# Pacing the indirect gathers: edge-count waits in the message stage, and a wider set of landing semaphores in the attention stage

A Trainium2 kernel in raw Bass, reviewed for correctness before it was run.

## The reference

~~~python
import numpy as np
import jax
import jax.numpy as jnp
def _softmax(x, axis=-1):
    return jax.nn.softmax(x, axis=axis)
def _gelu(x):
    return jax.nn.gelu(x, approximate=True)
def _silu(x):
    return jax.nn.silu(x)
def _sigmoid(x):
    return jax.nn.sigmoid(x)
def _layernorm(x, axis=-1, eps=1e-05):
    m = jnp.mean(x, axis=axis, keepdims=True)
    v = jnp.var(x, axis=axis, keepdims=True)
    return (x - m) / jnp.sqrt(v + eps)
def _scatter_add(tgt, idx, src, axis=0):
    return tgt.at[idx].add(src)
def _segment_sum(src, seg, n):
    return jax.ops.segment_sum(src, seg, n)
kernel_name = 'mk_gnn_resnorm_d2_gnn_r8_ce1a88'
def setup_inputs(seed: int=0):
    np.random.seed(seed)
    _w = jnp.asarray
    def _rec_inputs():
        import jax
        import jax.numpy as jnp
        _gk = jax.random.key(seed)
        x = -0.0003713 + 1 * jax.random.normal(jax.random.fold_in(_gk, 1), (6250, 256), jnp.float32)
        _s = jax.random.randint(jax.random.fold_in(_gk, 2), (100000,), 0, 6250, jnp.int32)
        _d = jax.random.randint(jax.random.fold_in(_gk, 3), (100000,), 0, 6250, jnp.int32)
        _loop = jnp.arange(6250, dtype=jnp.int32)
        src = jnp.concatenate([_s, _d, _loop])
        dst = jnp.concatenate([_d, _s, _loop])
        _o = jnp.argsort(dst, stable=True)
        src = src[_o]
        dst = dst[_o]
        edge_attr_128 = -0.000128692 + 0.999872 * jax.random.normal(jax.random.fold_in(_gk, 12), (206250, 128), jnp.float32)
        edge_attr_64 = -5.3897e-05 + 0.999841 * jax.random.normal(jax.random.fold_in(_gk, 13), (206250, 64), jnp.float32)
        return (x, src, dst, edge_attr_128, edge_attr_64)
    x, src, dst, edge_attr_128, edge_attr_64 = _rec_inputs()
    def _L0_gnn_setup():
        import jax, jax.numpy as jnp
        import numpy as np
        N_NODES = 6250
        N_EDGES = 50000
        D_NODE = 256
        D_EDGE = 64
        LN_EPS = 1e-06
        def _layer_norm(x, scale, bias):
            mu = jnp.mean(x, axis=-1, keepdims=True)
            var = jnp.mean(jnp.square(x - mu), axis=-1, keepdims=True)
            return (x - mu) * jax.lax.rsqrt(var + LN_EPS) * scale + bias
        def _glorot(key, shape):
            fan_in, fan_out = shape
            std = jnp.sqrt(2.0 / (fan_in + fan_out))
            return std * jax.random.normal(key, shape, dtype=jnp.float32)
        def _relu_mlp_skip(x, Ws, bs):
            n = len(Ws)
            for i, (W, b) in enumerate(zip(Ws, bs)):
                y = x @ W + b
                if i < n - 1:
                    y = jax.nn.relu(y)
                x = x + y if y.shape[-1] == x.shape[-1] else y
            return x
        key = jax.random.key(seed)
        ks = jax.random.split(key, 10)
        inp = {'nodes': jax.random.normal(ks[0], (N_NODES, D_NODE), dtype=jnp.float32), 'edges': jax.random.normal(ks[1], (N_EDGES, D_EDGE), dtype=jnp.float32), 'senders': jax.random.randint(ks[2], (N_EDGES,), 0, N_NODES, dtype=jnp.int32), 'receivers': jax.random.randint(ks[3], (N_EDGES,), 0, N_NODES, dtype=jnp.int32), 'W_message': _glorot(ks[4], (D_NODE + D_EDGE, D_NODE)), 'mlp_W0': _glorot(ks[5], (D_NODE, D_NODE)), 'mlp_b0': jnp.zeros((D_NODE,), jnp.float32), 'mlp_W1': _glorot(ks[6], (D_NODE, D_NODE)), 'mlp_b1': jnp.zeros((D_NODE,), jnp.float32), 'mlp_W2': _glorot(ks[7], (D_NODE, D_NODE)), 'mlp_b2': jnp.zeros((D_NODE,), jnp.float32), 'ln_aggr_scale': jnp.ones((D_NODE,), jnp.float32), 'ln_aggr_bias': jnp.zeros((D_NODE,), jnp.float32), 'ln_out_scale': jnp.ones((D_NODE,), jnp.float32), 'ln_out_bias': jnp.zeros((D_NODE,), jnp.float32)}
        return inp
    _L0_gnn_all = _L0_gnn_setup()
    _L0_gnn_in = {k: v for k, v in _L0_gnn_all.items() if k in ('W_message', 'mlp_W0', 'mlp_b0', 'mlp_W1', 'mlp_b1', 'mlp_W2', 'mlp_b2', 'ln_aggr_scale', 'ln_aggr_bias', 'ln_out_scale', 'ln_out_bias')}
    del _L0_gnn_all
    def _L1_gnn_setup():
        import jax, jax.numpy as jnp
        import numpy as np
        SLOPE = 0.2
        N_NODES = 1250
        N_EDGES = 40000
        D_NODE = 256
        D_EDGE = 128
        D_HID = 256
        key = jax.random.key(seed)
        ks = jax.random.split(key, 10)
        node_features = jax.random.normal(ks[0], (N_NODES, D_NODE), dtype=jnp.float32)
        edge_features = jax.random.normal(ks[1], (N_EDGES, D_EDGE), dtype=jnp.float32)
        edge_index = jax.random.randint(ks[2], (2, N_EDGES), 0, N_NODES, dtype=jnp.int64)
        def lin(k, fan_in, fan_out):
            lim = 1.0 / np.sqrt(fan_in)
            kw, kb = jax.random.split(k)
            W = jax.random.uniform(kw, (fan_in, fan_out), minval=-lim, maxval=lim, dtype=jnp.float32)
            b = jax.random.uniform(kb, (fan_out,), minval=-lim, maxval=lim, dtype=jnp.float32)
            return (W, b)
        w_W, w_b = lin(ks[3], D_NODE, D_HID)
        ew_W, ew_b = lin(ks[4], D_EDGE, D_HID)
        a_W, a_b = lin(ks[5], 3 * D_HID, 1)
        return {'node_features': node_features, 'edge_features': edge_features, 'edge_index': edge_index, 'w_W': w_W, 'w_b': w_b, 'ew_W': ew_W, 'ew_b': ew_b, 'a_W': a_W, 'a_b': a_b}
    _L1_gnn_all = _L1_gnn_setup()
    _L1_gnn_in = {k: v for k, v in _L1_gnn_all.items() if k in ('w_W', 'w_b', 'ew_W', 'ew_b', 'a_W', 'a_b')}
    del _L1_gnn_all
    return {'x': x, 'src': src, 'dst': dst, 'edge_attr_128': edge_attr_128, 'edge_attr_64': edge_attr_64, 'L0_gnn_W_message': _L0_gnn_in['W_message'], 'L0_gnn_mlp_W0': _L0_gnn_in['mlp_W0'], 'L0_gnn_mlp_b0': _L0_gnn_in['mlp_b0'], 'L0_gnn_mlp_W1': _L0_gnn_in['mlp_W1'], 'L0_gnn_mlp_b1': _L0_gnn_in['mlp_b1'], 'L0_gnn_mlp_W2': _L0_gnn_in['mlp_W2'], 'L0_gnn_mlp_b2': _L0_gnn_in['mlp_b2'], 'L0_gnn_ln_aggr_scale': _L0_gnn_in['ln_aggr_scale'], 'L0_gnn_ln_aggr_bias': _L0_gnn_in['ln_aggr_bias'], 'L0_gnn_ln_out_scale': _L0_gnn_in['ln_out_scale'], 'L0_gnn_ln_out_bias': _L0_gnn_in['ln_out_bias'], 'L1_gnn_w_W': _L1_gnn_in['w_W'], 'L1_gnn_w_b': _L1_gnn_in['w_b'], 'L1_gnn_ew_W': _L1_gnn_in['ew_W'], 'L1_gnn_ew_b': _L1_gnn_in['ew_b'], 'L1_gnn_a_W': _L1_gnn_in['a_W'], 'L1_gnn_a_b': _L1_gnn_in['a_b']}
def reference(x, src, dst, edge_attr_128, edge_attr_64, L0_gnn_W_message, L0_gnn_mlp_W0, L0_gnn_mlp_b0, L0_gnn_mlp_W1, L0_gnn_mlp_b1, L0_gnn_mlp_W2, L0_gnn_mlp_b2, L0_gnn_ln_aggr_scale, L0_gnn_ln_aggr_bias, L0_gnn_ln_out_scale, L0_gnn_ln_out_bias, L1_gnn_w_W, L1_gnn_w_b, L1_gnn_ew_W, L1_gnn_ew_b, L1_gnn_a_W, L1_gnn_a_b):
    import jax
    import jax.numpy as jnp
    def _L0_gnn_ref(nodes, edges, senders, receivers, W_message, mlp_W0, mlp_b0, mlp_W1, mlp_b1, mlp_W2, mlp_b2, ln_aggr_scale, ln_aggr_bias, ln_out_scale, ln_out_bias):
        import jax, jax.numpy as jnp
        import numpy as np
        N_NODES = 6250
        N_EDGES = 50000
        D_NODE = 256
        D_EDGE = 64
        LN_EPS = 1e-06
        def _layer_norm(x, scale, bias):
            mu = jnp.mean(x, axis=-1, keepdims=True)
            var = jnp.mean(jnp.square(x - mu), axis=-1, keepdims=True)
            return (x - mu) * jax.lax.rsqrt(var + LN_EPS) * scale + bias
        def _glorot(key, shape):
            fan_in, fan_out = shape
            std = jnp.sqrt(2.0 / (fan_in + fan_out))
            return std * jax.random.normal(key, shape, dtype=jnp.float32)
        def _relu_mlp_skip(x, Ws, bs):
            n = len(Ws)
            for i, (W, b) in enumerate(zip(Ws, bs)):
                y = x @ W + b
                if i < n - 1:
                    y = jax.nn.relu(y)
                x = x + y if y.shape[-1] == x.shape[-1] else y
            return x
        total_nodes = nodes.shape[0]
        sender_features = nodes[senders]
        msg_in = jnp.concatenate([sender_features, edges], axis=-1)
        messages = msg_in @ W_message
        agg = jax.ops.segment_sum(messages, receivers, num_segments=total_nodes)
        h = _layer_norm(jax.nn.relu(agg) + nodes, ln_aggr_scale, ln_aggr_bias)
        nodes_out = _relu_mlp_skip(h, [mlp_W0, mlp_W1, mlp_W2], [mlp_b0, mlp_b1, mlp_b2])
        nodes_new = _layer_norm(nodes + nodes_out, ln_out_scale, ln_out_bias)
        return nodes_new
    def _L1_gnn_ref(node_features, edge_features, edge_index, w_W, w_b, ew_W, ew_b, a_W, a_b):
        import jax, jax.numpy as jnp
        import numpy as np
        SLOPE = 0.2
        N_NODES = 1250
        N_EDGES = 40000
        D_NODE = 256
        D_EDGE = 128
        D_HID = 256
        N = node_features.shape[0]
        lrelu = lambda x: jax.nn.leaky_relu(x, negative_slope=SLOPE)
        h = lrelu(node_features @ w_W + w_b)
        edge_h = lrelu(edge_features @ ew_W + ew_b)
        tgt = edge_index[0]
        nbr = edge_index[1]
        h_i = h[tgt]
        h_j = h[nbr]
        e_ij = jnp.concatenate([h_i, h_j, edge_h], axis=-1) @ a_W + a_b
        seg_max = jax.ops.segment_max(e_ij, tgt, num_segments=N)
        ex = jnp.exp(e_ij - seg_max[tgt])
        seg_sum = jax.ops.segment_sum(ex, tgt, num_segments=N)
        alpha = ex / seg_sum[tgt]
        msg = alpha * h_j
        out = jax.ops.segment_sum(msg, tgt, num_segments=N)
        return lrelu(out)
    edge_index = jnp.stack([src, dst])
    x = _layernorm(x + _L0_gnn_ref(x, edge_attr_64, src, dst, L0_gnn_W_message, L0_gnn_mlp_W0, L0_gnn_mlp_b0, L0_gnn_mlp_W1, L0_gnn_mlp_b1, L0_gnn_mlp_W2, L0_gnn_mlp_b2, L0_gnn_ln_aggr_scale, L0_gnn_ln_aggr_bias, L0_gnn_ln_out_scale, L0_gnn_ln_out_bias), axis=-1)
    x = _layernorm(x + _L1_gnn_ref(x, edge_attr_128, edge_index, L1_gnn_w_W, L1_gnn_w_b, L1_gnn_ew_W, L1_gnn_ew_b, L1_gnn_a_W, L1_gnn_a_b), axis=-1)
    return x
_drawn_inputs = setup_inputs
def setup_inputs(seed=0):
    import zlib
    import numpy as np
    out = dict(_drawn_inputs(seed))
    spreads = {'L0_gnn_mlp_b0': (0.0, 0.276),
     'L0_gnn_mlp_b1': (0.0, 0.342),
     'L0_gnn_mlp_b2': (0.0, 0.336),
     'L0_gnn_ln_aggr_scale': (1.0, 0.2),
     'L0_gnn_ln_aggr_bias': (0.0, 0.1),
     'L0_gnn_ln_out_scale': (1.0, 0.2),
     'L0_gnn_ln_out_bias': (0.0, 0.1)}
    factors = {'edge_attr_128': 6.929, 'L1_gnn_ew_W': 7.481, 'L1_gnn_ew_b': 37.354, 'L1_gnn_a_W': 5.187}
    for name, (base, spread) in spreads.items():
        noise = np.random.default_rng([zlib.crc32(name.encode()), seed]).standard_normal(out[name].shape)
        drawn = base * np.exp(spread * noise) if base else spread * noise
        out[name] = jnp.asarray(drawn.astype(out[name].dtype))
    for name, factor in factors.items():
        out[name] = (out[name] * factor).astype(out[name].dtype)
    return out
~~~

## The kernel before

This version passed the check below.

Parts that the change does not touch are left out, as marked.

~~~python
from contextlib import ExitStack
import concourse.bass as bass
from concourse import mybir
ALU = mybir.AluOpType
ACT = mybir.ActivationFunctionType
F32 = mybir.dt.float32
BF16 = mybir.dt.bfloat16
I32 = mybir.dt.int32
U32 = mybir.dt.uint32
U16 = mybir.dt.uint16
AX = mybir.AxisListType
P = 128
GROUPS = (7, 7, 7, 7, 6)
TURN = len(GROUPS)
CH = sum(GROUPS)
TOFF = tuple(sum(GROUPS[:u]) for u in range(TURN))
L = 16
U = 2
TILES = L * U
EB = 4
SUMS = (5, 5, 5, 4, 4, 4, 4, 4)
HR = 4
SA = sum(SUMS)
NB_SUMS = len(SUMS)
SLOPE = 0.2
LN_EPS = 1e-6
RES_EPS = 1e-5
MASKED = -1e38
WHOLE = 12582912.0
LOWEST = -1e37
# ... lines 31 to 39 left out
def build(nc, a, n_nodes, n_edges):
    z = sizes(n_nodes, n_edges)
    NT, NB, GP, RT, EP, NPM, NCH = (z[n] for n in ("tiles", "blocks", "gp", "rec_tiles", "passes", "most_passes", "chunks"))
    USED, NTA = z["used"], z["sum_tiles"]
    NH = NB + 1
    D = a["x"].shape[1]
    DE0 = a["edge64"].shape[2]
    W0 = D + DE0
    KC = D // P
    HW = D + 2
    NS = NT // L
    NCK = z["block_chunks"]
    LAST_ROWS = n_nodes - (NB - 1) * P
    RC = -(-(RT + P) // P)
    SPAN = RC * P * P
    DUMP = RT * P
    FAR = 4096.0
    DST = 1 << (NB * P - 1).bit_length()
    NBP = NB + NB % 2
# ... lines 59 to 61 left out
    EIGHT = 8
    assert NB < EIGHT * EIGHT and NS <= P
    AT_ONCE = P // (2 * EIGHT)
    PIECE = 512 // (AT_ONCE * EIGHT)
    PIECE_TILES = PIECE * L
    PIECES = [(g, min(PIECE, NS - g)) for g in range(0, NS, PIECE)]
    CELL_BANKS = 7
    nodetab = nc.dram_tensor("nodetab", [NH * P, HW], F32, kind="Internal").ap()
    C = -(-(NPM + 1) // P)
    tab_rows = nc.dram_tensor("tab_rows", [3, C * P], I32, kind="Internal").ap()
    base_rows = nc.dram_tensor("base_rows", [P, C * 2], BF16, kind="Internal").ap()
    x1_rows = nc.dram_tensor("x1_rows", [NH * P, D], F32, kind="Internal").ap()
    recs = nc.dram_tensor("recs", [2 * SPAN, 1], F32, kind="Internal").ap()
    with ExitStack() as top:
        def sb(name, shape, dt=F32, ctx=top):
            return ctx.enter_context(nc.sbuf_tensor(name, shape, dt))
        def sem(name, ctx=top):
            return ctx.enter_context(nc.semaphore(name))
# ... lines 80 to 85 left out
        def stage_sem(name):
            return nc.alloc_semaphore(name=name)
        pairs = [top.enter_context(nc.psum_tensor(f"bank{i}", [P, 1024], F32)) for i in range(4)]
# ... lines 89 to 151 left out
        with ExitStack() as ctx:
# ... lines 153 to 246 left out
            W_LOADS = 1 + 3 + 6 + 1 + KC * 5 + 1 + 3
# ... lines 248 to 285 left out
            @block.gpsimd
            def _(pool):
                nc.gpsimd.iota(iota_i[:], pattern=[[1, P]], base=0, channel_multiplier=0).then_inc(iota_done, 1)
                nc.gpsimd.iota(lane_i[:], pattern=[[1, 1]], base=0, channel_multiplier=1).then_inc(iota_done, 1)
# ... lines 290 to 296 left out
                nc.gpsimd.memset(cells[:], 0.0).then_inc(cleared, 1)
                pool.wait_ge(cand_ready, 1)
                nc.gpsimd.partition_all_reduce(best[:].rearrange("p a b -> p (a b)"), cand[:].rearrange("p a b -> p (a b)"),
                                               P, bass.bass_isa.ReduceOp.max).then_inc(best_ready, 1)
            @block.tensor
            def _(pe):
                for j, (g0, many) in enumerate(PIECES):
# ... lines 304 to 314 left out
                    ins.then_inc(counted, 1)
                pe.wait_ge(kept, len(PIECES))
                for c in range(2 * EIGHT):
                    ins = nc.tensor.matmul(banks[7][:, 0:NS], to_block[:, c, :], cells[:, :, c], start=(c == 0), stop=(c == 2 * EIGHT - 1))
# ... lines 319 to 343 left out
            def _(dve):
# ... lines 345 to 497 left out
                link(v.tensor_copy(cnt[:, 0:NB], cnt_i[:, 0:NB]))
                link(v.tensor_scalar(cnt[:, 0:NB], cnt[:, 0:NB], 1.0 / CH, (CH - 1) / (2.0 * CH), ALU.mult, ALU.add))
                link(v.tensor_scalar(cnt[:, 0:NB], cnt[:, 0:NB], WHOLE, None, ALU.add))
                link(v.tensor_scalar(cnt[:, 0:NB], cnt[:, 0:NB], -WHOLE, 1.0, ALU.add, ALU.max))
                link(v.tensor_tensor_scan(cum[:, 0:NB], cnt[:, 0:NB], zrow[:, 0:NB], 0.0, ALU.add, ALU.add))
                link(v.tensor_tensor(diag[:, 0:NB], ident[:, 0:NB], cum[:, 0:NB], ALU.mult))
                link(v.tensor_reduce(end_col[:], diag[:, 0:NB], AX.X, ALU.add))
                v.tensor_scalar(past[:], gnum_c[:, 0:NCK + 1], end_col[:, 0:1], None, ALU.is_ge).then_inc(counts_ready, 1)
                link(v.tensor_tensor(first[:, 0:NB], cum[:, 0:NB], cnt[:, 0:NB], ALU.subtract))
                link(v.scalar_tensor_tensor(first[:, 0:NB], first[:, 0:NB], float(CH), iota_h[:, 0:NB], ALU.mult, ALU.add))
                link(v.tensor_tensor(diag[:, 0:NB], first[:, 0:NB], pick[:], ALU.mult))
                link(v.tensor_reduce(start_p[:], diag[:, 0:NB], AX.X, ALU.add))
# ... lines 510 to 521 left out
                link(v.tensor_scalar(q_end[:], q_end[:], 7, None, ALU.logical_shift_right))
                link(v.tensor_scalar(most[:], q_end[:], 1.0, None, ALU.max))
                link(v.memset(has[:], 0.0))
                link(v.tensor_tensor_scan(q_cum[:], most[:], has[:], 0.0, ALU.add, ALU.add))
# ... lines 526 to 532 left out
                link(v.tensor_copy(block_c[:], banks[2][:, 0:NCK + 1]))
                link(v.tensor_scalar(c_turns[:, 0:1], cum[:, NB - 1:NB], 2.0, None, ALU.max))
                link(v.tensor_scalar(c_turns[:, 1:2], cum[:, NB - 1:NB], 2.0, -1.0, ALU.max, ALU.add))
                link(v.tensor_copy(c_block[:], block_c[:]))
                link(v.scalar_tensor_tensor(c_tile[:], gnum_c[:, 0:NCK + 1], float(CH), block_c[:], ALU.mult, ALU.add))
                link(v.memset(c_go[:, 0:1], 0.0))
                link(v.tensor_tensor(c_go[:, 1:NCK + 1], block_c[:, 1:NCK + 1], block_c[:, 0:NCK], ALU.is_equal))
# ... lines 540 to 542 left out
        with ExitStack() as ctx:
            rows = sb("rows", [P, SA, W0], F32, ctx)
            hot = [sb(f"hot{u}", [P, max(SUMS), P], F32, ctx) for u in range(HR)]
            picked = [sb(f"picked{j}", [P, max(SUMS)], I32, ctx) for j in range(NB_SUMS)]
            rel = sb("rel", [P, SA], F32, ctx)
            base_cur = sb("base_cur", [P, 1], F32, ctx)
            go = sb("go", [P, 1], F32, ctx)
            feats = sb("feats", [P, 2 * EB * P], F32, ctx)
            unused = sb("unused", [P, EB, D + 2], BF16, ctx)
            r_cur = sb("r_cur", [P, TILES], F32, ctx)
            fold = sb("fold", [P, U, L // 2, NBP], BF16, ctx)
# ... lines 554 to 556 left out
            HALF = (NBP + L) // 2
            half = sb("half", [P, TILES, HALF], BF16, ctx)
            assert HALF % 2 == 1
            few = sb("few", [P, TILES, HALF // 2 + 1], BF16, ctx)
            hb = sb("hb", [P, TILES, NBP], BF16, ctx)
# ... lines 562 to 586 left out
            p_cur = sb("p_cur", [P, 1], F32, ctx)
            dve_done = sem("dve_done2", ctx)
            f_in = [sem(f"f_in{k}", ctx) for k in range(2)]
            x_in = [sem(f"x_in{j}", ctx) for j in range(NB_SUMS)]
            e_in = [sem(f"e_in{j}", ctx) for j in range(NB_SUMS)]
            o = {n: sem(n, ctx) for n in (
                "y_ready", "logit_ready", "hb_ready", "tri_ready", "tri_kept", "paired", "looked", "halved", "ranked",
                "slot_ready", "tagged_ready", "sorted", "rows_ready", "at_ready", "summed", "hot_ready",
                "picked_ready", "tot_ready", "base_ready", "rel_ready", "go_ready", "keys_ready", "folded", "packed", "turned", "parts_ready", "seeded", "primed")}
            rows_out = sem("rows_out", ctx)
            nx = {n: sem("n_" + n, ctx) for n in (
                "x", "s", "sps", "st", "agg", "h0", "h0ps", "h0t", "y0", "y1", "y2", "lift0", "lift1",
                "res0", "res1", "res2", "back", "x1", "x1ps", "x1t", "hid", "tab", "tab_out", "x1_out", "dve", "p", "var", "std", "root")}
            block = ctx.enter_context(nc.Block())
            TR, ND, YT = banks[7][:, 0:(KC + 1) * P], banks[7][:, 0:D], banks[7][:, D:2 * D]
            TRI = banks[4][:, 0:N2]
            LOGITS = (banks[0], banks[1], banks[2], banks[3], banks[6])
            RING = [b for many in (5, 4, 5, 4, 5, 4, 5) for b in range(many)]
            assert len(RING) == TILES
            SINCE = [next(n for n in range(1, TILES + 1) if RING[(kk - n) % TILES] == RING[kk]) for kk in range(TILES)]
            def logits_of(kk):
                return LOGITS[RING[kk % TILES]][:, 0:D + 2]
            SORT, TURNED, S_PS = banks[4][:, 0:3 * N2], banks[4][0:N2, 3 * N2:3 * N2 + P], banks[5][:, 0:W0]
            assert 3 * N2 + P <= 512
            Y0, LOG0, SUM0 = 2 * EB, max(n - kk for kk, n in enumerate(SINCE)), NB_SUMS
            STARTS = [sum(SUMS[:j]) for j in range(NB_SUMS)]
            BATCH = [j for j, n in enumerate(SUMS) for _ in range(n)]
            FIRST, LAST = 3, 30
            SUM_AT = [FIRST + s * (LAST - FIRST + 1) // SA for s in range(SA)]
            def count_of(eng):
                return eng.value_load(passes[0:1, 0:1], min_val=EP, max_val=NPM - 1)
            def block_at(eng, p):
                return eng.value_load(block_i[:, bass.ds(p, 1)], min_val=0, max_val=NB)
            def tile_at(eng, p):
                return eng.value_load(tile_i[:, bass.ds(p, 1)], min_val=0, max_val=USED)
            def edges_at(eng, p):
                return eng.value_load(edges_i[:, bass.ds(p, 1)], min_val=0, max_val=EP + 1)
            @block.sync
            def _(sp):
                def load_x(p):
                    sp.wait_ge(nx["x1"], p)
                    d = block_at(sp, p)
                    sp.dma_start(x_blk[:], a["x"][bass.ds(d * P, P), :]).then_inc(nx["x"], 16)
                n = count_of(sp)
                with passes_of(sp, 0, n) as p:
                    e = edges_at(sp, p)
                    t0 = tile_at(sp, p)
                    for c in range(TILES // EB):
                        sp.wait_ge(o["y_ready"], p * TILES + (c * EB - EB + Y0))
                        sp.dma_start(feats[:, c % 2 * EB * P:(c % 2 + 1) * EB * P],
                                     a["edge128"][:, bass.ds(e * (TILES * P) + c * EB * P, EB * P)]).then_inc(f_in[c % 2], 16)
                        j, at = c, STARTS[c]
                        sp.wait_ge(o["summed"], p * NB_SUMS + (j + 1))
                        sp.dma_start(rows[:, at:at + SUMS[j], D:W0], a["edge64"][:, bass.ds(t0 + at, SUMS[j]), :]).then_inc(e_in[j], 16)
                        if c == 0:
                            load_x(p)
                load_x(n)
                wait_alone(sp, (nx["tab_out"], n * 16 + 16))
            @block.gpsimd
            def _(pool):
                p_ = nc.gpsimd
                def write(p, u):
                    wait_alone(pool, (o["rows_ready"], p * U + (u + 1)), (o["at_ready"], p * U + (u + 1)), (rows_out, p * (U * 16) + u * 16))
                    pool.indirect_dma_start(out=recs, out_offset=bass.IndirectOffsetOnAxis(ap=at_now[u][0:N2, :].bitcast(U32), axis=0),
                                            in_=out_rows[u][0:N2, :], in_offset=None).then_inc(rows_out, 16)
                def gathers(p, *batches):
                    for j in batches:
                        wait_alone(pool, (o["picked_ready"], p * NB_SUMS + (j + 1)), (o["summed"], p * NB_SUMS + (j + 1)))
                        for s in range(SUMS[j]):
                            pool.indirect_dma_start(
                                out=rows[:, STARTS[j] + s, 0:D], out_offset=None, in_=a["x"],
                                in_offset=bass.IndirectOffsetOnAxis(ap=picked[j][:, s:s + 1].bitcast(U32), axis=0),
                            ).then_inc(x_in[j], 16)
                for u in range(U):
                    p_.memset(out_rows[u][:], 0.0).then_inc(o["rows_ready"], 1)
                n = count_of(pool)
                with passes_of(pool, 0, n) as p:
                    gathers(p, 0)
                    write(p, 0)
                    gathers(p, 1, 2)
                    write(p, 1)
                    gathers(p, 3, 4, 5, 6, 7)
                for m in range(2):
                    for u in range(U):
                        write(n + m, u)
                pool.wait_ge(rows_out, n * (U * 16) + 2 * U * 16)
            @block.tensor
            def _(pe):
                mm = nc.tensor.matmul
                def edge(p, kk):
                    c = kk // EB
                    if kk % EB == 0:
                        pe.wait_ge(f_in[c % 2], p * (TILES // EB // 2 * 16) + (c // 2 + 1) * 16)
                    if kk % 2 == 0:
                        pe.wait_ge(o["seeded"], p * TILES + (kk + 2))
                    y = logits_of(kk)
                    f0 = kk % (2 * EB)
                    mm(y, feats[:, f0 * P:(f0 + 1) * P], w_edge[:], start=False, stop=True, skip_group_check=True
                       ).then_inc(o["y_ready"], 1)
                def add_rows(p, kk):
                    for s in range(SA):
                        if SUM_AT[s] != kk:
                            continue
                        j = BATCH[s]
                        if s == 0:
                            pe.wait_ge(nx["s"], p + 1)
                        if s == STARTS[j]:
                            size = SUMS[j] * 16
                            pe.wait_ge(x_in[j], p * size + size)
                            pe.wait_ge(e_in[j], p * 16 + 16)
                            pe.wait_ge(o["hot_ready"], p * NB_SUMS + (j + 1))
                        ins = mm(S_PS, hot[j % HR][:, s - STARTS[j], :], rows[:, s, :], start=(s == 0), stop=(s == SA - 1),
                                 skip_group_check=True)
                        if s == STARTS[j] + SUMS[j] - 1:
                            ins.then_inc(o["summed"], 1)
                def triangle(p):
# ... lines 703 to 798 left out
            def _(act):
                s = nc.scalar
                AHEAD = 3
                def seed(p, kk):
                    act.wait_ge(o["logit_ready"], p * TILES + (kk - SINCE[kk % TILES] + 1 + LOG0))
                    s.copy(logits_of(kk), b_edge[:]).then_inc(o["seeded"], 1)
                def keep_triangle(p):
# ... lines 806 to 815 left out
                def pick(p, j, tile):
                    if not isinstance(p, int):
                        act.wait_ge(o["summed"], p * NB_SUMS + (j + 1))
                    s.copy(picked[j][:, 0:SUMS[j]], src_i[:, bass.ds(tile + STARTS[j], SUMS[j])]).then_inc(o["picked_ready"], 1)
                SUM_KK = [SUM_AT[at] for at in STARTS]
                pick_at = {(SUM_KK[j + 1] + 2 if j + 1 < NB_SUMS else TILES - 1): j for j in range(NB_SUMS)}
# ... lines 822 to 914 left out
            def _(dve):
# ... lines 916 to 963 left out
                SLOT_TILES = TILES // 4
# ... lines 965 to 976 left out
                def split_logits(w, at):
                    wait_alone(dve, (o["logit_ready"], w * TILES + LOG0))
                    v.tensor_tensor(r_rest[:], r_cur[:], r_cur[:].bitcast(BF16)[:, 1::2], ALU.subtract).then_inc(o["parts_ready"], 1)
                    v.tensor_copy(r_all[:, bass.ds(at, TILES)], r_cur[:])
# ... lines 981 to 990 left out
                def edge(p, kk):
                    dve.wait_ge(o["y_ready"], p * TILES + (kk + 1 + Y0))
                    v.scalar_tensor_tensor(unused[:, kk % EB, :], logits_of(kk), 0.0, a_relu[:], ALU.max, ALU.mult,
                                           accum_out=r_cur[:, kk:kk + 1]).then_inc(o["logit_ready"], 1)
# ... lines 995 to 1003 left out
                def one_hot(p, j):
                    if not isinstance(p, int):
                        dve.wait_ge(o["summed"], p * NB_SUMS + (j - HR + 1 + SUM0))
                    shape = [P, SUMS[j], P]
                    at = STARTS[j]
                    v.tensor_tensor(hot[j % HR][:, 0:SUMS[j], :], iota[:].unsqueeze(1).to_broadcast(shape),
                                    rel[:, at:at + SUMS[j]].unsqueeze(2).to_broadcast(shape), ALU.is_equal).then_inc(o["hot_ready"], 1)
                def take_sums(p):
                    dve.wait_ge(o["summed"], p * NB_SUMS + (NB_SUMS + SUM0))
                    dve.wait_ge(nx["sps"], p + 1)
                    wait_alone(dve, (o["go_ready"], p + 1))
                    v.scalar_tensor_tensor(s_cur[:], s_cur[:], go[:, 0:1], S_PS, ALU.mult, ALU.add).then_inc(nx["s"], 1)
                NDV = 16
# ... lines 1017 to 1077 left out
                SUM_KK = [SUM_AT[s] for s in STARTS]
# ... lines 1079 to 1158 left out
        with ExitStack() as ctx:
# ... lines 1160 to 1185 left out
            TRI, SORT = banks[6][:, 0:NB], banks[4][0:N2, 0:P]
# ... lines 1187 to 1195 left out
            def _(dve):
                v = nc.vector
                NG_STEPS = 8
# ... lines 1199 to 1201 left out
                def group(g):
# ... lines 1203 to 1222 left out
                    step(v.tensor_tensor(tagged[:, :, 1, 0:NB], hb[:], r_all[:, bass.ds(g * L + TILES, L)].unsqueeze(2).to_broadcast(cells),
                                         ALU.mult))
                    assert count[0] == NG_STEPS
                def q_now(g):
                    return dve.value_load(q_start[0:1, bass.ds(g, 1)], min_val=0, max_val=NS * (L + 1))
# ... lines 1228 to 1261 left out
            @block.gpsimd
            def _(pool):
                p = nc.gpsimd
                def group(g):
                    lo = pool.value_load(q_start[0:1, bass.ds(g, 1)], min_val=0, max_val=NS * (L + 1))
                    p.tensor_copy(rel[:], at_rel[:, bass.ds(g, 1)]).then_inc(place_step, 1)
                    p.tensor_copy(rem[:], left[:, bass.ds(g, 1)]).then_inc(place_step, 1)
                    wait_alone(pool, (place_step, g * 2 + lo * 6 + 2))
                def again(q, g):
                    def step(n, ins):
                        ins.then_inc(place_step, 1)
                        wait_alone(pool, (place_step, g * 2 + q * 6 + (2 + n)))
                    step(1, p.tensor_scalar(any_left[:], rem[:], 0.0, None, ALU.is_gt))
                    step(2, p.tensor_tensor(at_f[:], rel[:], any_left[:], ALU.mult))
# ... lines 1276 to 1278 left out
                    step(6, p.tensor_copy(at_now[:], at_f[:]))
                    wait_alone(pool, (rows_ready, q + 2))
                    pool.indirect_dma_start(out=recs, out_offset=bass.IndirectOffsetOnAxis(ap=at_now[0:N2, :].bitcast(U32), axis=0),
                                            in_=out_rows[0:N2, :], in_offset=None).then_inc(again_out, 16)
                    wait_alone(pool, (again_out, q * 16 + 16))
                    pool.sem_inc(sent, 1)
                pool.sem_inc(sent, 1)
                n = pool.value_load(redo[0:1, 0:1], min_val=1, max_val=NS)
                with pool.Fori(0, n) as g:
                    lo = pool.value_load(q_start[0:1, bass.ds(g, 1)], min_val=0, max_val=NS * (L + 1))
                    hi = pool.value_load(q_end[0:1, bass.ds(g, 1)], min_val=1, max_val=NS * (L + 1))
                    group(g)
                    with pool.Fori(lo, hi) as q:
                        again(q, g)
        mid.close()
        with ExitStack() as ctx:
# ... lines 1295 to 1298 left out
            staged = sb("staged", [P, 2, RC, P], F32, ctx)
            nbr = sb("nbr", [P, CH, HW], F32, ctx)
            nbr_idx = [sb(f"nbr_idx{u}", [P, GROUPS[u]], I32, ctx) for u in range(TURN)]
            logit = [sb(f"logit{u}", [P, GROUPS[u]], F32, ctx) for u in range(TURN)]
            off = sb("off", [P, CH, P], BF16, ctx)
            iota_bf = sb("iota_bf", [P, P], BF16, ctx)
            w = sb("w", [P, CH, P], F32, ctx)
            m_diag = [sb(f"m_diag{u}", [P, P], F32, ctx) for u in range(2)]
            m_old = sb("m_old", [P, 1], F32, ctx)
            p_here = sb("p_here", [P, 1], F32, ctx)
            best = [sb(f"best{u}", [P, 1], F32, ctx) for u in range(TURN)]
            m_new = [sb(f"m_new{u}", [P, 1], F32, ctx) for u in range(TURN)]
            m_rest = [sb(f"m_rest{u}", [P, 1], F32, ctx) for u in range(TURN)]
            decay = [sb(f"decay{u}", [P, 1], F32, ctx) for u in range(TURN)]
            o_cur = sb("o_cur", [P, HW], F32, ctx)
            inv = sb("inv", [P, 1], F32, ctx)
            y_cur = sb("y_cur", [P, D], F32, ctx)
            x1_cur = sb("x1_cur", [P, D], F32, ctx)
            stats = sb("stats_f", [P, 6], F32, ctx)
            mv = sb("mv_f", [P, 2], F32, ctx)
            std = sb("std_f", [P, 1], F32, ctx)
            rstd = sb("rstd_f", [P, 1], F32, ctx)
            eps = sb("eps_f", [P, 1], F32, ctx)
            out_cur = sb("out_cur", [P, D], F32, ctx)
            T_PS, M_PS, O_PS = pairs[0:2], banks[4:6], banks[6:8]
            PIECE = min(4, RC)
            recs_in = [[sem(f"recs_in{n}{k}", ctx) for k in range(2)] for n in range(2)]
            split = sem("split", ctx)
            decoded = sem("decoded", ctx)
            flipped = sem("flipped", ctx)
            CHUNKS = [(0, 0, PIECE), (1, 0, PIECE)] + [(n, c, min(4, RC - c)) for n in range(2) for c in range(PIECE, RC, 4)]
            idx_in = [sem(f"idx_in{u}", ctx) for u in range(TURN)]
            nbr_in = [sem(f"nbr_in{r}", ctx) for r in range(2)]
            def sems(name):
                return [sem(f"{name}{u}", ctx) for u in range(TURN)]
            summed = sems("weighted")
            logit_ready = sems("lg_ready")
            x_ready = sems("x_ready")
            turned = sems("turned")
            max_steps = sems("max_steps")
            m_row = sems("m_row")
            decay_ready = sems("decay_ready")
            below_ready = sems("below_ready")
            w_ready = sems("w_ready")
            added = sems("added")
            begun = sem("begun", ctx)
            bent = sem("bent_f", ctx)
            x1_in = sem("x1_in", ctx)
            x1_used = sem("x1_used", ctx)
            var_ready = sem("var_ready", ctx)
            std_ready = sem("std_ready", ctx)
            res_ready = sem("res_ready", ctx)
            tail_out = sem("tail_out", ctx)
            rows_done = sem("rows_done", ctx)
            block = ctx.enter_context(nc.Block())
            BEST, NEW, REST, DIAG = (4, 1), (4, 2), (4, 3), (4, 4)
            def back(i, u, n):
                return (i, u - n) if u >= n else (i - 1, u - n + TURN)
            def wait_group(eng, sems, i, u, n=0, step=(1, 1)):
                i, u = back(i, u, n)
                eng.wait_ge(sems[u], i * step[0] + step[1])
            def count_of(eng):
                return eng.value_load(c_turns[0:1, 0:1], min_val=2, max_val=NCK)
            def turns(eng, step):
                n = count_of(eng)
                last = eng.value_load(c_turns[0:1, 1:2], min_val=1, max_val=NCK)
                for u in range(TURN):
                    step(0, u, first=min(u, 2), ends=0)
                with passes_of(eng, 1, n) as i:
                    for u in range(TURN):
                        step(i, u, first=2, ends=0)
                for u in range(2):
                    step(last, TURN + u, first=2, ends=u + 1)
                return last
            def block_of(eng, i):
                return eng.value_load(c_block[0:1, bass.ds(i, 1)], min_val=0, max_val=NB)
            def tile_of(eng, i):
                return eng.value_load(c_tile[0:1, bass.ds(i, 1)], min_val=0, max_val=RT)
            def landed(i, t):
                return nbr_in[t % 2], i * (CH // 2 * 16) + (t // 2 + 1) * 16
            def landed_group(i, u):
                return [landed(i, TOFF[u] + GROUPS[u] - n) for n in (2, 1)]
            def group(u):
                return slice(TOFF[u], TOFF[u] + GROUPS[u])
            @block.sync
            def _(sp):
                for k, (c0, c1) in enumerate(((0, PIECE), (PIECE, RC))):
                    for n in range(2):
                        whole = recs[n * SPAN:(n + 1) * SPAN, :].rearrange("(c p w) o -> p c (w o)", p=P, w=P)
                        sp.dma_start(staged[:, n, c0:c1, :], whole[:, c0:c1, :]).then_inc(recs_in[n][k], 16)
                sp.wait_ge(decoded, 1)
                n = count_of(sp)
                last = sp.value_load(c_turns[0:1, 1:2], min_val=1, max_val=NCK)
                def load_idx(i):
                    t = tile_of(sp, i)
                    for u in range(TURN):
                        wait_alone(sp, *landed_group(i - 1, u))
                        sp.dma_start(nbr_idx[u][:], nbr_all[:, bass.ds(t + TOFF[u], GROUPS[u])]).then_inc(idx_in[u], 16)
                def load_x1(i):
                    d = block_of(sp, i)
                    if not isinstance(i, int):
                        wait_alone(sp, (x1_used, i))
                    sp.dma_start(x1_cur[:], x1_rows[bass.ds(d * P, P), :]).then_inc(x1_in, 16)
                def store(i):
                    d = sp.value_load(c_block[0:1, bass.ds(i, 1)], min_val=0, max_val=NB - 1)
                    tail = sp.value_load(c_tail[0:1, bass.ds(i, 1)], min_val=0, max_val=n_nodes - (P - LAST_ROWS))
                    wait_alone(sp, (res_ready, i + 1), (rows_done, i * 16))
                    if LAST_ROWS < P:
                        sp.dma_start(a["out"][bass.ds(tail, P - LAST_ROWS), :], out_cur[LAST_ROWS:P, :]).then_inc(tail_out, 16)
                        wait_alone(sp, (tail_out, i * 16 + 16))
                    sp.dma_start(a["out"][bass.ds(d * P, LAST_ROWS), :], out_cur[0:LAST_ROWS, :]).then_inc(rows_done, 16)
                load_idx(1)
                load_x1(0)
                with passes_of(sp, 1, n) as i:
                    load_idx(i + 1)
                    load_x1(i)
                    store(i - 1)
                store(last)
                wait_alone(sp, (rows_done, n * 16))
                for u in range(TURN):
                    wait_alone(sp, (idx_in[u], n * 16 + 16))
            @block.gpsimd
            def _(pool):
                n = count_of(pool)
                with passes_of(pool, 0, n) as i:
                    for u in range(TURN):
                        wait_alone(pool, (idx_in[u], i * 16 + 16), (summed[u], i))
                        for k in range(GROUPS[u]):
                            t = TOFF[u] + k
                            wait_alone(pool, landed(i, t - 2))
                            pool.indirect_dma_start(
                                out=nbr[:, TOFF[u] + k, :], out_offset=None, in_=nodetab,
                                in_offset=bass.IndirectOffsetOnAxis(ap=nbr_idx[u][:, k:k + 1].bitcast(U32), axis=0),
                            ).then_inc(nbr_in[t % 2], 16)
            @block.tensor
            def _(pe):
                mm = nc.tensor.matmul
                def row(i, u):
                    wait_group(pe, max_steps, i, u, step=DIAG)
                    mm(M_PS[u % 2][:, 0:P], ones[:], m_diag[u % 2][:], start=True, stop=True).then_inc(m_row[u], 1)
                def turn(i, u, first):
                    wait_group(pe, x_ready, i, u)
                    if first >= 2:
                        wait_group(pe, max_steps, i, u, 2 if u else 1, BEST)
                    for k in range(GROUPS[u]):
                        ins = nc.tensor.transpose(T_PS[u % 2][:, k * P:(k + 1) * P], w[:, TOFF[u] + k, :], ident[:])
                    ins.then_inc(turned[u], 1)
                def weigh(i, u, first):
                    wait_group(pe, w_ready, i, u)
                    if first >= 2:
                        wait_group(pe, added, i, u, 2 if u else 1)
                    for k in range(GROUPS[u]):
                        ins = mm(O_PS[u % 2][:, 0:HW], w[:, TOFF[u] + k, :], nbr[:, TOFF[u] + k, :], start=(k == 0),
                                 stop=(k == GROUPS[u] - 1))
                    ins.then_inc(summed[u], 1)
                def step(i, u, first, ends):
                    if first >= 1 and ends < 2:
                        row(*back(i, u, 1))
                    if not ends:
                        turn(i, u, 2 if not isinstance(i, int) else u)
                    if first >= 1 and ends < 2:
                        bi, bu = back(i, u, 1)
                        weigh(bi, bu, 2 if not isinstance(i, int) else bu)
                for j, (n, c, many) in enumerate(CHUNKS):
                    pe.wait_ge(recs_in[n][0 if c == 0 else 1], 16)
                    if j >= 8:
# ... lines 1465 to 1467 left out
                    ins.then_inc(flipped, 1)
                pe.wait_ge(split, len(CHUNKS))
                turns(pe, step)
            @block.scalar
            def _(act):
                s = nc.scalar
                def place_logits(i, u):
                    wait_group(act, logit_ready, i, u)
                    act.wait_ge(summed[u], i)
                    for k in range(GROUPS[u]):
                        ins = s.activation(w[:, TOFF[u] + k, :], off[:, TOFF[u] + k, :], ACT.Identity,
                                           bias=logit[u][:, k:k + 1])
                    ins.then_inc(x_ready[u], 1)
# ... lines 1481 to 1501 left out
            def _(dve):
# ... lines 1503 to 1506 left out
                v.tensor_copy(iota_bf[:], iota_one[:])
                for j, (n, c, many) in enumerate(CHUNKS):
                    dve.wait_ge(flipped, j + 1)
                    v.tensor_copy((code_i, r_at)[n][:, c * P:(c + many) * P], banks[j % 8][:, 0:many * P]).then_inc(split, 1)
                    if j == 0:
                        dve.wait_ge(split, 1)
                        for u in range(TURN):
                            v.tensor_scalar(nbr_idx[u][:], code_i[:, group(u)], DST - 1, None, ALU.bitwise_and).then_inc(idx_in[u], 16)
                dve.wait_ge(split, len(CHUNKS))
                v.tensor_scalar(nbr_all[:], code_i[:], DST - 1, None, ALU.bitwise_and).then_inc(decoded, 1)
                dve.wait_ge(decoded, 1)
# ... lines 1518 to 1530 left out
                def mask(i, u, t):
                    dve.wait_ge(x_ready[u], i)
                    for k in range(GROUPS[u]):
                        v.tensor_scalar(off[:, TOFF[u] + k, :], iota_bf[:], lane_f[:, bass.ds(t + (TOFF[u] + k), 1)], MASKED,
                                        ALU.not_equal, ALU.mult)
                def logits(i, u, t):
                    for on, count in landed_group(i, u):
                        dve.wait_ge(on, count)
                    v.tensor_tensor(logit[u][:], r_at[:, bass.ds(t + TOFF[u], GROUPS[u])],
                                    nbr[:, group(u), D], ALU.add).then_inc(logit_ready[u], 1)
                def maximum(i, u):
                    wait_group(dve, turned, i, u)
                    v.tensor_reduce(best[u][:], T_PS[u % 2][:, 0:GROUPS[u] * P], AX.X, ALU.max).then_inc(max_steps[u], 1)
                    wait_group(dve, max_steps, i, u, step=BEST)
                    former = m_new[u - 1] if u else m_old
                    v.scalar_tensor_tensor(m_new[u][:], best[u][:], p_here[:, 0:1], former[:], ALU.add,
                                           ALU.max).then_inc(max_steps[u], 1)
                    wait_group(dve, max_steps, i, u, step=NEW)
                    v.tensor_tensor(m_rest[u][:], m_new[u][:], p_here[:], ALU.subtract).then_inc(max_steps[u], 1)
# ... lines 1550 to 1563 left out
                NBENT = 7
# ... lines 1565 to 1643 left out
def kernel(**inputs):
# ... lines 1645 to 1650 left out
    a = {k: nc.dram_tensor(f"in_{k}", v.shape, mybir.dt.from_np(v.dtype), kind="ExternalInput").ap()
         for k, v in arrays.items()}
    a["out"] = nc.dram_tensor("out", inputs["x"].shape, F32, kind="ExternalOutput").ap()
# ... lines 1654 to 1657 left out
~~~

## The change

The change lets the gpsimd queue issue row gathers at a steadier rate. In the message stage each gather of `a["x"]` rows is tied to the tensor engine's edge count through `GATHER_AT`, and `Y0` is raised to a whole pass so that a pass's gathers can start during the pass before. In the attention stage the neighbour gathers use 17 semaphores instead of two. A new gather then needs only the first sign that the gather two places earlier is landing, while consumers wait for every gather of their group.

~~~diff
--- before.py
+++ after.py
@@ -607,12 +607,13 @@
             def logits_of(kk):
                 return LOGITS[RING[kk % TILES]][:, 0:D + 2]
             SORT, TURNED, S_PS = banks[4][:, 0:3 * N2], banks[4][0:N2, 3 * N2:3 * N2 + P], banks[5][:, 0:W0]
             assert 3 * N2 + P <= 512
-            Y0, LOG0, SUM0 = 2 * EB, max(n - kk for kk, n in enumerate(SINCE)), NB_SUMS
+            Y0, LOG0, SUM0 = TILES, max(n - kk for kk, n in enumerate(SINCE)), NB_SUMS
             STARTS = [sum(SUMS[:j]) for j in range(NB_SUMS)]
             BATCH = [j for j, n in enumerate(SUMS) for _ in range(n)]
             FIRST, LAST = 3, 30
+            GATHER_AT = [11 + s * (TILES - 1) // SA for s in range(SA)]
             SUM_AT = [FIRST + s * (LAST - FIRST + 1) // SA for s in range(SA)]
             def count_of(eng):
                 return eng.value_load(passes[0:1, 0:1], min_val=EP, max_val=NPM - 1)
             def block_at(eng, p):
@@ -652,8 +653,9 @@
                 def gathers(p, *batches):
                     for j in batches:
                         wait_alone(pool, (o["picked_ready"], p * NB_SUMS + (j + 1)), (o["summed"], p * NB_SUMS + (j + 1)))
                         for s in range(SUMS[j]):
+                            wait_alone(pool, (o["y_ready"], p * TILES + GATHER_AT[STARTS[j] + s]))
                             pool.indirect_dma_start(
                                 out=rows[:, STARTS[j] + s, 0:D], out_offset=None, in_=a["x"],
                                 in_offset=bass.IndirectOffsetOnAxis(ap=picked[j][:, s:s + 1].bitcast(U32), axis=0),
                             ).then_inc(x_in[j], 16)
@@ -1327,9 +1329,9 @@
             decoded = sem("decoded", ctx)
             flipped = sem("flipped", ctx)
             CHUNKS = [(0, 0, PIECE), (1, 0, PIECE)] + [(n, c, min(4, RC - c)) for n in range(2) for c in range(PIECE, RC, 4)]
             idx_in = [sem(f"idx_in{u}", ctx) for u in range(TURN)]
-            nbr_in = [sem(f"nbr_in{r}", ctx) for r in range(2)]
+            nbr_in = [sem(f"nbr_in{r}", ctx) for r in range(17)]
             def sems(name):
                 return [sem(f"{name}{u}", ctx) for u in range(TURN)]
             summed = sems("weighted")
             logit_ready = sems("lg_ready")
@@ -1373,12 +1375,16 @@
             def block_of(eng, i):
                 return eng.value_load(c_block[0:1, bass.ds(i, 1)], min_val=0, max_val=NB)
             def tile_of(eng, i):
                 return eng.value_load(c_tile[0:1, bass.ds(i, 1)], min_val=0, max_val=RT)
+            NR = len(nbr_in)
+            assert CH % NR == 0
             def landed(i, t):
-                return nbr_in[t % 2], i * (CH // 2 * 16) + (t // 2 + 1) * 16
+                return nbr_in[t % NR], i * (CH // NR * 16) + (t // NR + 1) * 16
+            def landing(i, t):
+                return nbr_in[t % NR], i * (CH // NR * 16) + t // NR * 16 + 1
             def landed_group(i, u):
-                return [landed(i, TOFF[u] + GROUPS[u] - n) for n in (2, 1)]
+                return [landed(i, TOFF[u] + k) for k in range(GROUPS[u])]
             def group(u):
                 return slice(TOFF[u], TOFF[u] + GROUPS[u])
             @block.sync
             def _(sp):
@@ -1424,13 +1430,14 @@
                     for u in range(TURN):
                         wait_alone(pool, (idx_in[u], i * 16 + 16), (summed[u], i))
                         for k in range(GROUPS[u]):
                             t = TOFF[u] + k
-                            wait_alone(pool, landed(i, t - 2))
+                            if k >= 2 or u:
+                                wait_alone(pool, landing(i, t - 2))
                             pool.indirect_dma_start(
                                 out=nbr[:, TOFF[u] + k, :], out_offset=None, in_=nodetab,
                                 in_offset=bass.IndirectOffsetOnAxis(ap=nbr_idx[u][:, k:k + 1].bitcast(U32), axis=0),
-                            ).then_inc(nbr_in[t % 2], 16)
+                            ).then_inc(nbr_in[t % NR], 16)
             @block.tensor
             def _(pe):
                 mm = nc.tensor.matmul
                 def row(i, u):
~~~

## The check

The check is the build for the chip, then a run in the instruction-level simulator with its race detector on. The run must end, and the outputs must be finite and agree with the reference within bounds. The ways it can end:

A. it passes
B. a data race: two accesses to the same memory (SBUF, PSUM or DRAM) that nothing orders, a PSUM bank conflict among them
C. a semaphore race: a wait that different increments can meet, or an increment or clear that is not ordered with a wait and can change what the wait sees
D. deadlock or hang: instructions wait on each other for ever, whether the build finds the cycle, the simulator stops, or the run times out
E. NaN or inf turns up in an output or on the way
F. wrong values: finite, but they differ from the reference by more than the check allows
G. a read of memory that was never written or still holds another tile's data, or an access out of bounds
H. the build refuses the kernel: no space, an operand or instruction that the hardware rules do not allow, or a check of the builder such as low-precision accumulation
I. the chip stops the program with an error

## The review, before the run

**Message stage, `y_ready` counts.** `SUMS` adds up to 35, so `GATHER_AT[s] = 11 + s*31//35` runs from 11 to 41. With `Y0 = TILES = 32`, pass p waits for tiles 11 to 32 of pass p-1, or for tiles 1 to 9 of pass p when s ≥ 25. In pass 0 the starting count of 32 satisfies every s ≤ 24. The waits of `sp` and `dve` use `Y0` by name and shift with it. The code that primes the count is not shown and is assumed to use the name too.

**Message stage, deadlock.**
- Batch 7 (s 31 to 34) needs 9 tiles of pass p, and `add_rows` asks for it at kk = 27.
- Batch 5 (s 23 to 26) needs at most 2 tiles and is asked for at kk = 21.
- Batches 0 to 2 need only tiles of pass p-1.
- `write(p, 1)` sits behind `gathers(p, 1, 2)`, whose last threshold is tile 23 of pass p-1. By the visible `rows_ready` counts, its buffer is next needed in pass p.

No cycle appears. The data waits on `picked_ready`, `summed` and `x_in` are unchanged.

**Attention stage, data.** `nbr` slots are still guarded by `(summed[u], i)`. `nbr_idx[u]` is reloaded only after `landed_group(i - 1, u)`, which now names every gather of the group. `logits` waits for the same list. The RAW and WAR edges look sound provided each `landed` wait means what it says.

**Attention stage, counts.** CH = 34 and NR = 17, so each semaphore gets 32 per turn. `landed` gives `i*32 + 16` or `i*32 + 32`, which is arithmetically right. Fifteen extra semaphores bring the visible ones in this stage to about 88, which should fit. `k >= 2 or u` avoids a negative threshold at i = 0.

**Attention stage, semaphore reuse: the place of least trust.** Gather t shares its semaphore with gather t-17, and consumers wait at the count between them. That is safe only if t-17 has finished before t is issued.

The old code waited for the full 16 of t-2 with two semaphores, so at most one DMA per semaphore was in flight. The new `landing` asks for only `+ 1`. The Trainium skill ("DMA: Bandwidth & Descriptors") says an intermediate value does not show which bytes have landed. It also says two DMAs in flight on one semaphore can fill each other's count.

Take gather (i, 17) and gather (i, 0), both on `nbr_in[0]`. `summed[2] >= i` and `idx_in[2]` speak of turn i-1. Only `landing(i, 0)`, one increment of sixteen, stands between them. The wait for `i*32 + 16` can be met partly by gather 17.

If a DMA's 16 counts as one event, `landing` orders gathers 0 to 31. Gathers 32 and 33 still escape, because the waits that covered them (t = 0 and 1 of the next turn) are now skipped.
- Gather (i, 32) uses `nbr_in[15]`, and so does (i+1, 15).
- Before (i+1, 15), pool has `summed[2] >= i+1`. On the tensor engine that follows `turn(i, 3)`, so it covers groups 0 to 3 (t ≤ 27).
- `idx_in[2]` speaks only of groups 0 to 2 of turn i.
- Nothing visible before it waits for t 32 and 33 of group 4.

So the waits for `i*32 + 32` in `logits(i, 4)` and `load_idx(i+1)` can be met by either gather. Sharing the gpsimd queue does not order completions. Elsewhere this kernel waits explicitly between DMAs of one queue (`tail_out`, `rows_out`, `again_out`). Thirty-four semaphores would have closed this, since the previous user would be the same slot a turn earlier, behind `summed[u]`.

**What could still make it pass.** A detector that treats one software queue as FIFO would accept it. So would hidden vector code that waits for group 4 earlier. In simulated time the earlier gather finishes long before, so values should be right.

**Numerics.** The arithmetic is unchanged.

A 0.37, B 0.04, C 0.48, D 0.04, E 0.01, F 0.02, G 0.01, H 0.02, I 0.01

Forecast: C

## The result

The version failed with a semaphore race.

~~~text
SemaphoreRace: Pool (I-4010) waits for semaphore $190 nbr_in0 >= 1, which can be met part-way through Pool (I-3999) (incremented it to 16): on hardware the wait may pass before all of it has landed.
~~~

## The repair

A later version passed the same check. Against the failing version:

~~~diff
--- before.py
+++ after.py
@@ -1294,18 +1294,19 @@
                         again(q, g)
         mid.close()
         with ExitStack() as ctx:
             code_i = sb("code_i", [P, RC * P], I32, ctx)
             lane_f = sb("lane_f", [P, RC * P], F32, ctx)
             nbr_all = sb("nbr_all", [P, RC * P], I32, ctx)
             r_at = sb("r_at", [P, RC * P], F32, ctx)
             staged = sb("staged", [P, 2, RC, P], F32, ctx)
             nbr = sb("nbr", [P, CH, HW], F32, ctx)
+            apart = sb("apart_f", [P, CH, 2], F32, ctx)
             nbr_idx = [sb(f"nbr_idx{u}", [P, GROUPS[u]], I32, ctx) for u in range(TURN)]
             logit = [sb(f"logit{u}", [P, GROUPS[u]], F32, ctx) for u in range(TURN)]
             off = sb("off", [P, CH, P], BF16, ctx)
             iota_bf = sb("iota_bf", [P, P], BF16, ctx)
             w = sb("w", [P, CH, P], F32, ctx)
             m_diag = [sb(f"m_diag{u}", [P, P], F32, ctx) for u in range(2)]
             m_old = sb("m_old", [P, 1], F32, ctx)
             p_here = sb("p_here", [P, 1], F32, ctx)
             best = [sb(f"best{u}", [P, 1], F32, ctx) for u in range(TURN)]
@@ -1324,32 +1325,33 @@
             out_cur = sb("out_cur", [P, D], F32, ctx)
             T_PS, M_PS, O_PS = pairs[0:2], banks[4:6], banks[6:8]
             PIECE = min(4, RC)
             recs_in = [[sem(f"recs_in{n}{k}", ctx) for k in range(2)] for n in range(2)]
             split = sem("split", ctx)
             decoded = sem("decoded", ctx)
             flipped = sem("flipped", ctx)
             CHUNKS = [(0, 0, PIECE), (1, 0, PIECE)] + [(n, c, min(4, RC - c)) for n in range(2) for c in range(PIECE, RC, 4)]
             idx_in = [sem(f"idx_in{u}", ctx) for u in range(TURN)]
-            nbr_in = [sem(f"nbr_in{r}", ctx) for r in range(17)]
+            nbr_in = [sem(f"nbr_in{u}", ctx) for u in range(TURN)]
             def sems(name):
                 return [sem(f"{name}{u}", ctx) for u in range(TURN)]
             summed = sems("weighted")
             logit_ready = sems("lg_ready")
             x_ready = sems("x_ready")
             turned = sems("turned")
             max_steps = sems("max_steps")
             m_row = sems("m_row")
             decay_ready = sems("decay_ready")
             below_ready = sems("below_ready")
             w_ready = sems("w_ready")
             added = sems("added")
             begun = sem("begun", ctx)
+            set_apart = sem("set_apart", ctx)
             bent = sem("bent_f", ctx)
             x1_in = sem("x1_in", ctx)
             x1_used = sem("x1_used", ctx)
             var_ready = sem("var_ready", ctx)
             std_ready = sem("std_ready", ctx)
             res_ready = sem("res_ready", ctx)
             tail_out = sem("tail_out", ctx)
             rows_done = sem("rows_done", ctx)
             block = ctx.enter_context(nc.Block())
@@ -1370,41 +1372,33 @@
                     for u in range(TURN):
                         step(i, u, first=2, ends=0)
                 for u in range(2):
                     step(last, TURN + u, first=2, ends=u + 1)
                 return last
             def block_of(eng, i):
                 return eng.value_load(c_block[0:1, bass.ds(i, 1)], min_val=0, max_val=NB)
             def tile_of(eng, i):
                 return eng.value_load(c_tile[0:1, bass.ds(i, 1)], min_val=0, max_val=RT)
-            NR = len(nbr_in)
-            assert CH % NR == 0
-            def landed(i, t):
-                return nbr_in[t % NR], i * (CH // NR * 16) + (t // NR + 1) * 16
-            def landing(i, t):
-                return nbr_in[t % NR], i * (CH // NR * 16) + t // NR * 16 + 1
-            def landed_group(i, u):
-                return [landed(i, TOFF[u] + k) for k in range(GROUPS[u])]
             def group(u):
                 return slice(TOFF[u], TOFF[u] + GROUPS[u])
             @block.sync
             def _(sp):
                 for k, (c0, c1) in enumerate(((0, PIECE), (PIECE, RC))):
                     for n in range(2):
                         whole = recs[n * SPAN:(n + 1) * SPAN, :].rearrange("(c p w) o -> p c (w o)", p=P, w=P)
                         sp.dma_start(staged[:, n, c0:c1, :], whole[:, c0:c1, :]).then_inc(recs_in[n][k], 16)
                 sp.wait_ge(decoded, 1)
                 n = count_of(sp)
                 last = sp.value_load(c_turns[0:1, 1:2], min_val=1, max_val=NCK)
                 def load_idx(i):
                     t = tile_of(sp, i)
                     for u in range(TURN):
-                        wait_alone(sp, *landed_group(i - 1, u))
+                        wait_alone(sp, (nbr_in[u], i * (GROUPS[u] * 16)))
                         sp.dma_start(nbr_idx[u][:], nbr_all[:, bass.ds(t + TOFF[u], GROUPS[u])]).then_inc(idx_in[u], 16)
                 def load_x1(i):
                     d = block_of(sp, i)
                     if not isinstance(i, int):
                         wait_alone(sp, (x1_used, i))
                     sp.dma_start(x1_cur[:], x1_rows[bass.ds(d * P, P), :]).then_inc(x1_in, 16)
                 def store(i):
                     d = sp.value_load(c_block[0:1, bass.ds(i, 1)], min_val=0, max_val=NB - 1)
                     tail = sp.value_load(c_tail[0:1, bass.ds(i, 1)], min_val=0, max_val=n_nodes - (P - LAST_ROWS))
@@ -1422,27 +1416,27 @@
                 store(last)
                 wait_alone(sp, (rows_done, n * 16))
                 for u in range(TURN):
                     wait_alone(sp, (idx_in[u], n * 16 + 16))
             @block.gpsimd
             def _(pool):
                 n = count_of(pool)
                 with passes_of(pool, 0, n) as i:
                     for u in range(TURN):
-                        wait_alone(pool, (idx_in[u], i * 16 + 16), (summed[u], i))
+                        wait_alone(pool, (idx_in[u], i * 16 + 16), (summed[u], i), (set_apart, i * TURN + u))
                         for k in range(GROUPS[u]):
-                            t = TOFF[u] + k
-                            if k >= 2 or u:
-                                wait_alone(pool, landing(i, t - 2))
                             pool.indirect_dma_start(
                                 out=nbr[:, TOFF[u] + k, :], out_offset=None, in_=nodetab,
                                 in_offset=bass.IndirectOffsetOnAxis(ap=nbr_idx[u][:, k:k + 1].bitcast(U32), axis=0),
-                            ).then_inc(nbr_in[t % NR], 16)
+                            ).then_inc(nbr_in[u], 16)
+                            nc.gpsimd.memset(apart[:, TOFF[u] + k, 0:1], 0.0)
+                            ins = nc.gpsimd.memset(apart[:, TOFF[u] + k, 1:2], 0.0)
+                        ins.then_inc(set_apart, 1)
             @block.tensor
             def _(pe):
                 mm = nc.tensor.matmul
                 def row(i, u):
                     wait_group(pe, max_steps, i, u, step=DIAG)
                     mm(M_PS[u % 2][:, 0:P], ones[:], m_diag[u % 2][:], start=True, stop=True).then_inc(m_row[u], 1)
                 def turn(i, u, first):
                     wait_group(pe, x_ready, i, u)
                     if first >= 2:
@@ -1535,20 +1529,19 @@
                     v.scalar_tensor_tensor(m_old[:], m_new[TURN - 1][:], go, low, ALU.mult, ALU.add).then_inc(begun, 1)
                     v.tensor_copy(p_here[:], p_all[:, bass.ds(d, 1)]).then_inc(begun, 1)
                     wait_alone(dve, (begun, i * 2 + 2))
                 def mask(i, u, t):
                     dve.wait_ge(x_ready[u], i)
                     for k in range(GROUPS[u]):
                         v.tensor_scalar(off[:, TOFF[u] + k, :], iota_bf[:], lane_f[:, bass.ds(t + (TOFF[u] + k), 1)], MASKED,
                                         ALU.not_equal, ALU.mult)
                 def logits(i, u, t):
-                    for on, count in landed_group(i, u):
-                        dve.wait_ge(on, count)
+                    dve.wait_ge(nbr_in[u], (i + 1) * (GROUPS[u] * 16))
                     v.tensor_tensor(logit[u][:], r_at[:, bass.ds(t + TOFF[u], GROUPS[u])],
                                     nbr[:, group(u), D], ALU.add).then_inc(logit_ready[u], 1)
                 def maximum(i, u):
                     wait_group(dve, turned, i, u)
                     v.tensor_reduce(best[u][:], T_PS[u % 2][:, 0:GROUPS[u] * P], AX.X, ALU.max).then_inc(max_steps[u], 1)
                     wait_group(dve, max_steps, i, u, step=BEST)
                     former = m_new[u - 1] if u else m_old
                     v.scalar_tensor_tensor(m_new[u][:], best[u][:], p_here[:, 0:1], former[:], ALU.add,
                                            ALU.max).then_inc(max_steps[u], 1)
~~~

## Which parts matter

Each of these was run through the same check:

- only the part of the repair at lines 1303 to 1303 (from `nbr_idx = [sb(f"nbr_idx{u}", [P, GROUPS[u]], I32, ctx) for u in range(`) of the failing version: failed with a semaphore race, as before
- only the part of the repair at lines 1333 to 1333 (from `nbr_in = [sem(f"nbr_in{r}", ctx) for r in range(17)]`) of the failing version: was refused by the build ("AssertionError:  /   line 1661, in kernel: build(nc, a, n_nodes, n_edges) /   line 1380, in build: assert CH % NR == 0")
- only the part of the repair at lines 1401 to 1401 (from `wait_alone(sp, *landed_group(i - 1, u))`) of the failing version: failed with a semaphore race, as before

## Why

The fault is in the attention stage, in the pool's new pacing wait. `landing(i, t)` returns `nbr_in[t % NR], i * (CH // NR * 16) + t // NR * 16 + 1`. The pool waits on `landing(i, t - 2)` before each gather, except the first two of a turn.

With CH = 34 and NR = 17 the threshold is `i*32 + (t//17)*16 + 1`. The reported wait is on `nbr_in0` for at least 1. That value arises only with i = 0 and `t - 2` = 0, so the waiter stands before gather t = 2 of the first turn. The only gather that has touched `nbr_in[0]` by then is t = 0, whose `then_inc(nbr_in[t % NR], 16)` takes it from 0 to 16.

The order on pool is therefore: issue gather 0, issue gather 1, then wait for `nbr_in0 >= 1`. A DMA's 16 is a count made up of separate completions. A threshold of 1 lies strictly between 0 and 16, so it can be met while most of gather 0 is outstanding. The tool says this: "can be met part-way through Pool (I-3999) (incremented it to 16)". The formula always adds 1 to a multiple of 16, so every `landing` wait has this form and the first one reached is reported.

A second weakness comes with it. Gathers t and t+17 share a semaphore. Once pool moves on after one increment, no line shown makes t finish before t+17 is issued. The `landed` wait at `i*32 + 16` could then be filled partly by gather t+17. The message does not report this, and whether the check would have done so next is not shown.

The repair removes `landing` and its wait from the pool's loop. It also goes to one semaphore per group, `nbr_in = [sem(f"nbr_in{u}", ctx) for u in range(TURN)]`, and waits only for whole totals:
- `logits` waits for `(i + 1) * (GROUPS[u] * 16)`, which is 112 for u = 0 in the first turn.
- `load_idx(i)` waits for `i * (GROUPS[u] * 16)`.

Up to seven gathers may be in flight on one semaphore, but the total is reached only when all have landed. The next turn's gathers of that group cannot fill it: they need `idx_in[u]`, and that load is issued only after the same total has been met. This is a cure, since no wait on `nbr_in` in the lines shown has a threshold inside a transfer, or one that a later transfer on the same semaphore can fill.

The `apart` buffer, its memsets and `set_apart` hold a group's gathers back until the previous group's last memset has finished. They appear to be there to space the gathers in place of the removed wait, and they order no gather's landing.

The part runs are consistent with this. Adding only the `apart` buffer line left the race, and so did changing only the `load_idx` wait; neither touches the pool wait. Changing only the semaphore list was refused because 34 % 5 is 4, so `assert CH % NR == 0` fails. That says nothing about the race. Removing only the `landing` wait was not run. It should end this message, but would still leave t and t+17 sharing a semaphore.

The message-stage edits (`GATHER_AT`, `Y0 = TILES`, the extra `y_ready` wait) are untouched by the repair, and the repaired version passed. They are not the fault.

## On a chip

The reported wait only paces: gather 2 writes its own slot of `nbr`, so passing early harms no data at that point. The loss of order behind it could do harm, because gathers t and t+17 may be in flight on one semaphore and `logits` may then read rows that have not landed; the Trainium skill ("DMA: Bandwidth & Descriptors") reports stale reads on trn2 from two in-flight DMAs on one semaphore. For this kernel that rests on the skill page and the code; no chip run is shown.

## The review in hindsight

The forecast was right, and the deciding step was noticing that "The new `landing` asks for only `+ 1`" and that an intermediate value does not show which bytes have landed.

The review then looked for the failure further on than it happened. It worked through gathers 0 and 17, then (i, 32) and (i+1, 15), and allowed that "If a DMA's 16 counts as one event, `landing` orders gathers 0 to 31." The check does not count it as one event. It objected at the first `landing` wait, with one gather on the semaphore and no sharing at all. Putting i = 0 and t = 2 into the formula gives 1 against an increment of 16, which shows it.

The escape "A detector that treats one software queue as FIFO would accept it" was unsupported: a threshold inside one transfer is partial whatever order the queue keeps. It is among the reasons the review gave for a pass, on which it put 0.37 against 0.48 for C.

## What to carry to other kernels

When a change alters a wait on a DMA semaphore, put in the first trip's numbers, then a later trip's, and check that the threshold equals a complete sum of the increments issued on that semaphore up to the transfer waited for. A value inside one transfer's 16 was refused here even though the wait served only for pacing. Where several DMAs share a semaphore, check that every wait is for the group's full total and that the next user cannot be issued before that total is reached, as in the repaired `nbr_in[u]`. To space transfers, use something other than a partial count of the transfer itself.
